# A change to a kernel

A Trainium2 kernel in raw Bass. Each change is traced through the code before it is run; then its result is given, and at the end why.

## The inputs

The reference program's inputs, by name, type and shape:

~~~text
x: float32 [32, 128, 32, 32]
L0_conv_gamma: float32 [128]
L0_conv_beta: float32 [128]
L0_conv_w_in: float32 [256, 128]
L0_conv_b_in: float32 [256]
L0_conv_w_ih: float32 [512, 256]
L0_conv_b_ih: float32 [512]
L0_conv_w_hh: float32 [512, 512]
L0_conv_b_hh: float32 [512]
L0_conv_w_out: float32 [128, 512]
L0_conv_b_out: float32 [128]
L1_attn_Wq: float32 [128, 128]
L1_attn_bq: float32 [128]
L1_attn_Wk: float32 [128, 128]
L1_attn_bk: float32 [128]
L1_attn_Wv: float32 [128, 128]
L1_attn_bv: float32 [128]
L1_attn_Wo: float32 [128, 128]
L1_attn_bo: float32 [128]
L1_attn_Ws: float32 [128, 1]
L1_attn_bs: float32 [1]
L1_ffn_gate_w: float32 [64, 128]
L1_ffn_gate_b: float32 [64]
L1_ffn_weight1: float32 [64, 129, 512]
L1_ffn_weight2: float32 [64, 513, 128]
~~~

## The kernel

This version passes the check below. Parts that the changes do not touch are left out, as marked.

~~~python
from contextlib import ExitStack
import concourse.bass as bass
from concourse import mybir
from concourse.alu_op_type import AluOpType as ALU
F32 = mybir.dt.float32
F16 = mybir.dt.float16
I32 = mybir.dt.int32
ACT = mybir.ActivationFunctionType
AX_X = mybir.AxisListType.X
B, C, L = 32, 128, 1024
GROUPS = 32
RIN, RH = 256, 512
KI, KH = RIN // 128, RH // 128
T = 8
NBLK = L // T
# ... lines 16 to 22 left out
LO_SCALE = 2.0 ** 12
NEG = -1.0e30
DECAY = 0.9048374180359595
SCALE = 1.0 / C ** 0.5
ACT_ID = ACT.Identity
class Chain:
    def __init__(self, eng, sem, base=0):
        self.eng, self.sem, self.base, self.n = eng, sem, base, 0
    def step(self, ins):
        self.n += 1
        ins.then_inc(self.sem, 1)
        self.eng.wait_ge(self.sem, self.base + self.n)
# ... lines 35 to 42 left out
    def sem(self, name):
        return self.ctx.enter_context(self.nc.semaphore(name))
def load_and_norm(nc, d, x_sb, scale_cb, shift_cb):
    NLOAD = 8
    PER = B // NLOAD
    with ExitStack() as ctx:
        st = Store(nc, ctx)
# ... lines 50 to 70 left out
        var_ready = st.sem("var_ready")
# ... lines 72 to 74 left out
        with nc.Block() as block:
# ... lines 76 to 90 left out
            def _(pool):
                nc.gpsimd.memset(half_neg[:], -0.5).then_inc(pow_ready, 1)
                pool.wait_ge(pow_ready, 1)
                pool.wait_ge(var_ready, 1)
                nc.gpsimd.tensor_tensor(gr[:], t2[:], half_neg[:], ALU.pow).then_inc(rstd_ready, 1)
                pool.wait_ge(var_ready, 2)
                nc.gpsimd.tensor_tensor(bn[:, 3:4], bn[:, 2:3], half_neg[:, 0:1], ALU.pow).then_inc(rstd_ready, 1)
            @block.vector
            def _(dve):
# ... lines 100 to 112 left out
                ch = Chain(dve, dve_step)
                v.tensor_copy(moments[:, 0, :], mv[:, :, 0]).then_inc(moments_ready, 1)
                ch.step(v.tensor_tensor(t1[:], mv[:, :, 0], mv[:, :, 0], ALU.mult))
                v.tensor_tensor(moments[:, 1, :], t1[:], mv[:, :, 1], ALU.add).then_inc(moments_ready, 1)
                dve.wait_ge(group_ready, 1)
                ch.step(v.tensor_copy(gn[:], ps_gn[:]))
                ch.step(v.tensor_tensor(t1[:], gn[:, 0, :], gn[:, 0, :], ALU.mult))
                ch.step(v.tensor_tensor(t1[:], gn[:, 1, :], t1[:], ALU.subtract))
                v.tensor_scalar(t2[:], t1[:], 1e-5, None, ALU.add).then_inc(var_ready, 1)
                dve.wait_ge(rstd_ready, 1)
                ch.step(v.tensor_tensor(t1[:], mv[:, :, 0], gn[:, 0, :], ALU.subtract))
                ch.step(v.tensor_tensor(vm[:], t1[:], gr[:], ALU.mult))
                ch.step(v.tensor_tensor(t1[:], gr[:], gr[:], ALU.mult))
                ch.step(v.tensor_tensor(t1[:], t1[:], mv[:, :, 1], ALU.mult))
                ch.step(v.tensor_reduce(bn[:, 0:1], vm[:], AX_X, ALU.add))
                ch.step(v.tensor_scalar(bn[:, 1:2], bn[:, 0:1], 1.0 / B, None, ALU.mult))
                ch.step(v.tensor_scalar(t2[:], vm[:], bn[:, 1:2], None, ALU.subtract))
                ch.step(v.tensor_tensor(t2[:], t2[:], t2[:], ALU.mult))
                ch.step(v.tensor_tensor(e2[:], t1[:], t2[:], ALU.add))
                ch.step(v.tensor_reduce(bn[:, 4:5], e2[:], AX_X, ALU.add))
                v.tensor_scalar(bn[:, 2:3], bn[:, 4:5], 1.0 / B, 1e-5, ALU.mult, ALU.add).then_inc(var_ready, 1)
                dve.wait_ge(rstd_ready, 2)
                dve.wait_ge(params_loaded, 48)
                ch.step(v.tensor_tensor(bn[:, 5:6], bn[:, 3:4], gamma[:], ALU.mult))
                ch.step(v.tensor_scalar(scale_cb[:], gr[:], bn[:, 5:6], None, ALU.mult))
                ch.step(v.tensor_tensor(t1[:], gn[:, 0, :], gr[:], ALU.mult))
                ch.step(v.tensor_scalar(t1[:], t1[:], bn[:, 1:2], bn[:, 5:6], ALU.add, ALU.mult))
                ch.step(v.tensor_scalar(shift_cb[:], t1[:], -1.0, beta[:, 0:1], ALU.mult, ALU.add))
def rnn_layer(nc, d, x_sb, scale_cb, shift_cb, ln_r, ln_mr, spikes):
    with ExitStack() as ctx:
        st = Store(nc, ctx)
        w_in = st.sb("w_in", [C, RIN])
        w_ih = st.sb("w_ih", [128, KI, RH])
        xg_all = st.sb("xg_all", [128, 2, T, KH, B])
        w_hh = xg_all[:].rearrange("p a t k b -> p (a t k b)").rearrange("p (k m) -> p k m", k=KH)
        b_in = st.sb("b_in", [128, KI])
        b_ih = st.sb("b_ih", [128, KH])
        b_hh = st.sb("b_hh", [128, KH])
        b_g = st.sb("b_g", [128, KH])
        b_out = st.sb("b_out", [C, 1])
        stat_w = st.sb("stat_w", [C, 2, 32])
        ws = st.sb("ws", [C, 1])
        bs = st.sb("bs", [B, 1])
        mean_w = st.sb("mean_w", [C, C])
        w_abs = st.sb("w_abs", [128, 4, 2])
        w_scale = st.sb("w_scale", [128, 2, 2])
        w_hi = st.sb("w_hi", [128, KH, RH], F16)
        w_lo = st.sb("w_lo", [128, KH, RH], F16)
        w_hi_s = st.sb("w_hi_s", [128, KH, RH], F16)
        o_hi = st.sb("o_hi", [128, KH, C], F16)
        o_lo = st.sb("o_lo", [128, KH, C], F16)
        o_hi_s = st.sb("o_hi_s", [128, KH, C], F16)
        ws_c = st.sb("ws_c", [C, 1])
        h_hi = [st.sb(f"h_hi{p}", [128, KH, T, B], F16) for p in range(2)]
        h_lo = [st.sb(f"h_lo{p}", [128, KH, T, B], F16) for p in range(2)]
        h = [st.sb(f"h_{s}", [128, 2, B]) for s in "ab"]
        hi4 = [st.sb(f"hi4_{s}", [128, 2, B], F16) for s in "ab"]
        xg = [xg_all[:, p] for p in range(2)]
        pre = [[st.sb(f"pre{s}{i}", [128, 2, B]) for i in range(2)] for s in "ab"]
        xn = st.sb("xn", [C, T, B])
        xn_s = st.sb("xn_s", [C, T, B])
        tz = st.sb("tz", [128, KI, T * B])
        w_out = tz[:].rearrange("p k n -> p (k n)").rearrange("p (k m) -> p k m", k=KH)
        inp = st.sb("inp", [128, KI, T * B])
        yb = st.sb("yb", [C, T, B])
        y = st.sb("y", [C, T, B])
        ysq = st.sb("ysq", [C, T, B])
        rows = st.sb("rows", [96, B, T])
        sm = st.sb("sm", [B, 3, T])
        ln_t = st.sb("ln_t", [B, 5, T])
        one8 = st.sb("one8", [B, T])
        cur = [st.sb(f"cur{p}", [B, T]) for p in range(2)]
        half_neg = st.sb("half_neg2", [B, T])
        mem = st.sb("mem", [B, 1])
        memp = st.sb("memp", [B, T])
        ps_h = [[st.ps(f"ps_h{s}{i}", [128, 512]) for i in range(2)] for s in "ab"]
        ps_xg = [st.ps(f"ps_xg{i}", [128, 2, T * B]) for i in range(2)]
        ps_z = st.ps("ps_z", [128, KI, T * B])
        ps_y = st.ps("ps_y", [128, 512])
        loaded = st.sem("rnn_loaded")
        setup = st.sem("rnn_setup")
        mean_ready = st.sem("mean_ready")
        psum_ready = [st.sem(f"psum_ready_{s}") for s in "ab"]
        pre_ready = [st.sem(f"pre_ready_{s}") for s in "ab"]
        hi_ready = [st.sem(f"hi_ready_{s}") for s in "ab"]
        h_ready = [st.sem(f"h_ready_{s}") for s in "ab"]
        hi4_ready = [st.sem(f"hi4_ready_{s}") for s in "ab"]
        lo_ready = [st.sem(f"lo_ready_{s}") for s in "ab"]
        w_step = st.sem("w_step")
        w_max = st.sem("w_max")
        rows_ready = st.sem("rows_ready")
        rows_moved = st.sem("rows_moved")
        xn_step = st.sem("xn_step")
        xn_ready = st.sem("xn_ready")
        z_ready = st.sem("z_ready")
        tz_ready = st.sem("tz_ready")
        inp_ready = st.sem("inp_ready")
        xgp_ready = st.sem("xgp_ready")
        xg_ready = st.sem("xg_ready")
        yp_ready = st.sem("yp_ready")
        yb_ready = st.sem("yb_ready")
        y_ready = st.sem("y_ready")
# ... lines 215 to 225 stand in the diff
        def tokens(g):
            return x_sb[:, :, bass.ds(g * T, T)].rearrange("c b l -> c l b")
        with nc.Block() as block:
            @block.sync
            def _(sp):
                for dst, name in ((w_in, "L0_conv_w_in"), (w_ih, "L0_conv_w_ih"),
                                  (b_in, "L0_conv_b_in"), (b_ih, "L0_conv_b_ih"),
                                  (b_hh, "L0_conv_b_hh"), (b_out, "L0_conv_b_out"), (ws, "L1_attn_Ws"),
                                  (mean_w, "c_mean")):
                    sp.dma_start(dst[:], d[name]).then_inc(loaded, 16)
                sp.dma_start(w_hh, d["L0_conv_w_hh"]).then_inc(loaded, 16)
                sp.dma_start(w_out, d["L0_conv_w_out"]).then_inc(loaded, 16)
                sp.dma_start(bs[:], d["L1_attn_bs"].partition_broadcast(B)).then_inc(loaded, 16)
                def move(g):
                    sp.wait_ge(rows_ready, g + 1)
                    if not isinstance(g, int) or g > 0:
                        sp.wait_ge(cur_ready, g)
                    for i in range(3):
                        sp.dma_start(sm[:, i, :], rows[32 * i:32 * i + 1, :, :]
                                     ).then_inc(rows_moved, 16)
                move(0)
                with sp.Fori(1, NBLK) as g:
                    move(g)
                sp.wait_ge(rows_moved, 48 * NBLK)
            def pe_inproj(pe, g):
                pe.wait_ge(xn_ready, g + 1)
                if not isinstance(g, int) or g > 0:
                    pe.wait_ge(inp_ready, g)
                for m in range(KI):
                    last = nc.tensor.matmul(ps_z[:, m, :], w_in[:, m * 128:(m + 1) * 128],
                                            xn[:].rearrange("c t b -> c (t b)"), start=(m == 0), stop=True,
                                            skip_group_check=True)
                last.then_inc(z_ready, 1)
            def pe_xgate(pe, g, m):
                if m == 0:
                    pe.wait_ge(inp_ready, g + 1)
                if m % 2 == 0 and (not isinstance(g, int) or g > 0):
                    pe.wait_ge(xg_ready, 2 * g - 1 + m // 2)
                for k in range(KI):
                    last = nc.tensor.matmul(ps_xg[m // 2][:, m % 2, :], w_ih[:, k, m * 128:(m + 1) * 128],
                                            inp[:, k, :], start=(m % 2 == 0 and k == 0), stop=(k == KI - 1),
                                            skip_group_check=True)
                if m % 2 == 1:
                    last.then_inc(xgp_ready, 1)
            def pe_yproj(pe, g, p, half):
                if half == 0 and after(g):
                    pe.wait_ge(rows_ready, g)
                for k in (2 * half, 2 * half + 1):
                    for n, (w, hx) in enumerate(((o_hi, h_hi), (o_lo, h_hi), (o_hi_s, h_lo))):
                        last = nc.tensor.matmul(ps_y[:, 0:T * B], w[:, k, :],
                                                hx[p][:, k].rearrange("q t b -> q (t b)"),
                                                start=(k == 0 and n == 0), stop=(k == KH - 1 and n == 2),
                                                skip_group_check=True)
                if half == 1:
                    last.then_inc(yp_ready, 1)
            def pe_stats(pe, g):
                pe.wait_ge(y_ready, g + 1)
                for i in range(2):
                    nc.tensor.matmul(ps_y[32 * i:32 * i + 32, 0:T * B], stat_w[:, i, :],
                                     y[:].rearrange("c t b -> c (t b)"), start=True, stop=True)
                pe.wait_ge(ysq_ready, g + 1)
                nc.tensor.matmul(ps_y[64:96, 0:T * B], stat_w[:, 0, :], ysq[:].rearrange("c t b -> c (t b)"),
                                 start=True, stop=True).then_inc(stp_ready, 1)
            def pe_block(pe, g, p, ahead1=True, ahead2=True, behind=True):
                for s in range(T):
                    i = s % 2
                    q, r = (p, s - 1) if s else (1 - p, T - 1)
                    def mm(half, ks, w, hx, first=False, last=False):
                        for k in ks:
                            for m in (2 * half, 2 * half + 1):
                                ins = nc.tensor.matmul(ps_h[half][i][:, (m % 2) * B:(m % 2 + 1) * B],
                                                       w[:, k, m * 128:(m + 1) * 128], hx[q][:, k, r, :],
                                                       start=(first and k == 0 and m % 2 == 0), stop=last,
                                                       skip_group_check=True)
                        if last:
                            ins.then_inc(psum_ready[half], 1)
                    lo_chunks, hi_chunks = (0, 1), (2, 3)
                    pe.wait_ge(hi_ready[0], g * T + s + 1)
                    for half in range(2):
                        mm(half, lo_chunks, w_hi, h_hi, first=True)
                        mm(half, lo_chunks, w_lo, h_hi)
                    pe.wait_ge(hi_ready[1], g * T + s + 1)
                    mm(0, hi_chunks, w_hi, h_hi)
                    mm(0, hi_chunks, w_lo, h_hi)
                    pe.wait_ge(lo_ready[0], g * T + s + 1)
                    mm(0, lo_chunks, w_hi_s, h_lo)
                    mm(1, lo_chunks, w_hi_s, h_lo)
                    pe.wait_ge(lo_ready[1], g * T + s + 1)
                    mm(0, hi_chunks, w_hi_s, h_lo, last=True)
                    mm(1, hi_chunks, w_hi, h_hi)
                    mm(1, hi_chunks, w_lo, h_hi)
                    mm(1, hi_chunks, w_hi_s, h_lo, last=True)
                    if s in (0, 1) and behind:
                        pe_yproj(pe, g - 1, 1 - p, s)
                    if s in (2, 3, 5, 6) and ahead1:
                        pe_xgate(pe, g + 1, (2, 3, 5, 6).index(s))
                    if s == 4 and behind:
                        pe_stats(pe, g - 1)
                    if s == 7 and ahead2:
                        pe_inproj(pe, g + 2)
            def act_z(act, g):
                act.wait_ge(z_ready, g + 1)
                if not isinstance(g, int) or g > 0:
                    act.wait_ge(inp_ready, g)
                for m in range(KI):
                    last = nc.scalar.activation(tz[:, m, :], ps_z[:, m, :], ACT.Tanh, bias=b_in[:, m:m + 1])
                last.then_inc(tz_ready, 1)
            def act_xg(act, g, p, half):
                act.wait_ge(xgp_ready, 2 * g + half + 1)
                for m in (2 * half, 2 * half + 1):
                    last = nc.scalar.activation(xg[p][:, :, m, :],
                                                ps_xg[half][:, m % 2, :].rearrange("q (t b) -> q t b", b=B),
                                                ACT_ID, bias=b_g[:, m:m + 1])
                last.then_inc(xg_ready, 1)
            def act_rows(act, g):
                act.wait_ge(stp_ready, g + 1)
                if not isinstance(g, int) or g > 0:
                    act.wait_ge(rows_moved, 48 * g)
                nc.scalar.copy(rows[:].rearrange("q b t -> q t b"),
                               ps_y[0:96, 0:T * B].rearrange("q (t b) -> q t b", b=B)).then_inc(rows_ready, 1)
            def act_y(act, g):
                act.wait_ge(yp_ready, g + 1)
                if after(g):
                    act.wait_ge(y_ready, g)
                nc.scalar.activation(yb[:], ps_y[:, 0:T * B].rearrange("c (t b) -> c t b", b=B), ACT_ID,
                                     bias=b_out[:, 0:1], scale=w_scale[:, 1, 1:2]).then_inc(yb_ready, 1)
            def act_block(act, g, p, ahead1=True, ahead2=True, behind=True):
                for s in range(T):
                    for half in range(2):
                        act.wait_ge(pre_ready[half], g * T + s + 1)
                        nc.scalar.activation(h_hi[p][:, 2 * half:2 * half + 2, s, :], pre[half][s % 2][:],
                                             ACT.Tanh).then_inc(hi_ready[half], 1)
                        nc.scalar.activation(h[half][:], pre[half][s % 2][:], ACT.Tanh).then_inc(h_ready[half], 1)
                    if s == 1 and behind:
                        act_y(act, g - 1)
                    if s == 3 and ahead1:
                        act_xg(act, g + 1, 1 - p, 0)
                    if s == 4 and behind:
                        act_rows(act, g - 1)
                    if s == 6 and ahead1:
                        act_xg(act, g + 1, 1 - p, 1)
                    if s == 7 and ahead2:
                        act_z(act, g + 2)
            def dve_inp(dve, g, m):
                if m == 0:
                    dve.wait_ge(tz_ready, g + 1)
                    if after(g):
                        dve.wait_ge(xgp_ready, 2 * g)
                ins = nc.vector.scalar_tensor_tensor(inp[:, m, :], ps_z[:, m, :], b_in[:, m:m + 1], tz[:, m, :],
# ... lines 375 to 399 stand in the diff
                    for half in range(2):
                        dve.wait_ge(psum_ready[half], g * T + s + 1)
                        nc.vector.scalar_tensor_tensor(
# ... lines 403 to 423 stand in the diff
                nc.gpsimd.tensor_tensor(xn_s[:], tokens(g), scale_cb[:].unsqueeze(1).to_broadcast([C, T, B]),
                                        ALU.mult).then_inc(xn_step, 1)
                pool.wait_ge(xn_step, g + 1)
                nc.gpsimd.tensor_tensor(xn[:], xn_s[:], shift_cb[:].unsqueeze(1).to_broadcast([C, T, B]),
                                        ALU.add).then_inc(xn_ready, 1)
            def pool_y(pool, g):
                pool.wait_ge(yb_ready, g + 1)
                if after(g):
                    pool.wait_ge(stp_ready, g)
                nc.gpsimd.tensor_tensor(y[:], yb[:], tokens(g), ALU.add).then_inc(y_ready, 1)
                pool.wait_ge(y_ready, g + 1)
# ... lines 435 to 444 stand in the diff
                ch.step(nc.gpsimd.tensor_tensor(ln_t[:, 4, :], dot, r, ALU.mult))
                if free:
                    pool.wait_ge(spk_ready, g - 1)
                nc.gpsimd.tensor_tensor(cur[p][:], ln_t[:, 4, :], bs[:, 0:1].to_broadcast([B, T]), ALU.add
                                        ).then_inc(cur_ready, 1)
            def pool_block(pool, g, p, ahead2=True, behind=True, behind2=True):
                if ahead2:
                    pool_xn(pool, g + 2)
                if behind:
                    pool_y(pool, g - 1)
                    pool_ln(pool, g - 1, 1 - p, behind2)
            FRONT, TAIL = 4, 2
            def run(eng, one):
                for g in range(FRONT):
                    one(eng, g, g % 2)
                with eng.Fori(0, (NBLK - FRONT - TAIL) // 2) as it:
                    for q in range(2):
                        one(eng, it * 2 + (FRONT + q), q)
                for g in range(NBLK - TAIL, NBLK):
                    one(eng, g, g % 2)
            def near(g, lo=0, hi=NBLK):
                return not isinstance(g, int) or lo <= g < hi
            @block.tensor
            def _(pe):
                pe.wait_ge(loaded, 16 * NLOADS)
                nc.tensor.matmul(ps_y[:, 0:1], mean_w[:], ws[:]).then_inc(mean_ready, 1)
                pe.wait_ge(setup, SETUP)
                pe_inproj(pe, 0)
                for m in range(KH):
                    pe_xgate(pe, 0, m)
                pe_inproj(pe, 1)
                run(pe, lambda e, g, p: pe_block(e, g, p, near(g + 1), near(g + 2), near(g - 1)))
                for half in range(2):
                    pe.wait_ge(lo_ready[half], L + 1)
                pe_yproj(pe, NBLK - 1, 1, 0)
                pe_yproj(pe, NBLK - 1, 1, 1)
                pe_stats(pe, NBLK - 1)
            @block.scalar
            def _(act):
                act.wait_ge(loaded, 16 * NLOADS)
                act.wait_ge(setup, SETUP)
                act_z(act, 0)
                act_xg(act, 0, 0, 0)
                act_xg(act, 0, 0, 1)
                act_z(act, 1)
                run(act, lambda e, g, p: act_block(e, g, p, near(g + 1), near(g + 2), near(g - 1)))
                act_y(act, NBLK - 1)
                act_rows(act, NBLK - 1)
            @block.vector
            def _(dve):
                v = nc.vector
                dve.wait_ge(loaded, 16 * NLOADS)
                v.tensor_reduce(w_abs[:, 0, 0:1], w_hh.rearrange("p k m -> p (k m)"), AX_X, ALU.max,
                                apply_absolute_value=True)
                v.tensor_reduce(w_abs[:, 0, 1:2], w_out.rearrange("p k m -> p (k m)"), AX_X, ALU.max,
                                apply_absolute_value=True).then_inc(w_max, 1)
                v.memset(mem[:], 0.0).then_inc(setup, 1)
                v.memset(half_neg[:], -0.5).then_inc(setup, 1)
                v.memset(one8[:], 1.0).then_inc(setup, 1)
                v.tensor_tensor(b_g[:], b_ih[:], b_hh[:], ALU.add).then_inc(setup, 1)
                for half in range(2):
                    ks = slice(2 * half, 2 * half + 2)
                    v.memset(h_hi[1][:, ks, T - 1, :], 0.0).then_inc(hi_ready[half], 1)
                    v.memset(h_lo[1][:, ks, T - 1, :], 0.0).then_inc(lo_ready[half], 1)
                dve.wait_ge(w_max, 2)
                ch = Chain(dve, w_step)
                ch.step(v.tensor_scalar(w_abs[:, 3, :], w_abs[:, 1, :], 1e-30, None, ALU.max))
                ch.step(v.tensor_scalar(w_abs[:, 2, :].bitcast(I32), w_abs[:, 3, :].bitcast(I32), 0x7F800000, None,
                                        ALU.bitwise_and))
                ch.step(v.reciprocal(w_abs[:, 3, :], w_abs[:, 2, :]))
                ch.step(v.tensor_scalar(w_scale[:, 0, :], w_abs[:, 3, :], W_TOP, None, ALU.mult))
                v.tensor_scalar(w_scale[:, 1, :], w_abs[:, 2, :], 1.0 / W_TOP, None, ALU.mult).then_inc(setup, 1)
                for i, (w, hi, lo, hi_s) in enumerate(((w_hh, w_hi, w_lo, w_hi_s), (w_out, o_hi, o_lo, o_hi_s))):
                    scale = w_scale[:, 0, i:i + 1]
                    ch.step(v.tensor_scalar(hi[:], w, scale, None, ALU.mult))
                    v.scalar_tensor_tensor(lo[:], w, scale, hi[:], ALU.mult, ALU.subtract).then_inc(setup, 1)
                    v.tensor_scalar(hi_s[:], hi[:], 1.0 / LO_SCALE, None, ALU.mult).then_inc(setup, 1)
                dve.wait_ge(mean_ready, 1)
                ch.step(v.tensor_tensor(ws_c[:], ws[:], ps_y[:, 0:1], ALU.subtract))
                v.memset(stat_w[:, 0, :], 1.0 / C).then_inc(setup, 1)
                v.tensor_copy(stat_w[:, 1, :], ws_c[:].to_broadcast([C, 32])).then_inc(setup, 1)
                dve.wait_ge(setup, SETUP)
# ... lines 527 to 537 stand in the diff
                nc.gpsimd.partition_all_reduce(w_abs[:, 1, :], w_abs[:, 0, :], 128, bass.bass_isa.ReduceOp.max
                                               ).then_inc(w_max, 1)
                pool.wait_ge(setup, SETUP)
                pool.wait_ge(loaded, 16 * NLOADS)
                pool_xn(pool, 0)
                pool_xn(pool, 1)
                run(pool, lambda e, g, p: pool_block(e, g, p, near(g + 2), near(g - 1), near(g - 2)))
                pool_y(pool, NBLK - 1)
                pool_ln(pool, NBLK - 1, 1)
def after(g, n=1):
    return not isinstance(g, int) or g >= n
def apart(eng, sem):
    eng.sem_inc(sem, 1)
def pipelined(eng, count, front, tail, one):
    for i in range(front):
        one(i, i // 2, i % 2)
    with eng.Fori(0, (count - front - tail) // 2) as it:
        for p in range(2):
            one(it * 2 + (front + p), it + front // 2, p)
    for i in range(count - tail, count):
        one(i, i // 2, i % 2)
def build_mask(nc, d, spikes, ln_r, ln_mr, mask, wvo, bvo):
    with ExitStack() as ctx:
        st = Store(nc, ctx)
        ones = st.sb("ones", [B, Q])
        key_bias = st.sb("key_bias", [Q, L])
        local_bias = st.sb("local_bias", [Q, L])
        tri = st.sb("tri", [Q, 2 * Q])
        wv_t = st.sb("wv_t", [C, C])
        wo = st.sb("wo", [C, C])
        bv = st.sb("bv", [C, 1])
        bv_cols = st.sb("bv_cols", [C, C])
        ps_n = st.ps("ps_n", [Q, 2, 512])
        ps_w = st.ps("ps_w", [C, 2, 512])
        loaded = st.sem("mask_loaded")
        ready = st.sem("mask_inputs_ready")
        counted = st.sem("counted")
        step = st.sem("mask_step")
        saved = st.sem("ln_saved")
        with nc.Block() as block:
            @block.sync
            def _(sp):
                for dst, name in ((tri, "c_tri"), (wv_t, "L1_attn_Wv"), (wo, "L1_attn_Wo"), (bv, "L1_attn_bv")):
                    sp.dma_start(dst[:], d[name]).then_inc(loaded, 16)
                sp.dma_start(d["s_ln"][0], ln_r[:]).then_inc(saved, 16)
                sp.dma_start(d["s_ln"][1], ln_mr[:]).then_inc(saved, 16)
                sp.wait_ge(saved, 32)
            @block.tensor
            def _(pe):
                pe.wait_ge(ready, 1)
                for h in range(2):
                    last = nc.tensor.matmul(ps_n[:, h, :], ones[:], spikes[:, h * 512:(h + 1) * 512])
                last.then_inc(counted, 1)
                pe.wait_ge(loaded, 64)
                nc.tensor.matmul(ps_w[:, 0, 0:C], wv_t[:], wo[:])
                pe.wait_ge(ready, 2)
                nc.tensor.matmul(ps_w[:, 1, 0:C], bv_cols[:], wo[:]).then_inc(counted, 1)
            @block.vector
            def _(dve):
                v = nc.vector
                v.memset(ones[:], 1.0).then_inc(ready, 1)
                dve.wait_ge(loaded, 64)
                v.tensor_copy(bv_cols[:], bv[:, 0:1].to_broadcast([C, C])).then_inc(ready, 1)
                dve.wait_ge(counted, 1)
                ch = Chain(dve, step)
                ch.step(v.tensor_scalar(key_bias[:], ps_n[:].rearrange("p a b -> p (a b)"), 0.5, NEG,
                                        ALU.is_lt, ALU.mult))
                ch.step(v.tensor_copy(local_bias[:], key_bias[:]))
                ch.step(v.memset(local_bias[:].rearrange("p (a b) -> p a b", b=STRIDE)[:, :, 0], NEG))
                ch.step(v.memset(local_bias[:, 0:FIRST], NEG))
                for i in range(NQ):
                    lo = 0 if i else Q
                    v.tensor_tensor(mask[:, i, lo:2 * Q], tri[:, lo:2 * Q],
                                    local_bias[:, (i - 1) * Q + lo:(i + 1) * Q], ALU.add)
                    v.tensor_copy(mask[:, i, 2 * Q:2 * Q + FIRST], key_bias[:, 0:FIRST])
                    v.tensor_copy(mask[:, i, 2 * Q + FIRST:],
                                  key_bias[:].rearrange("p (a b) -> p a b", b=STRIDE)[:, 1:, 0])
                dve.wait_ge(counted, 2)
                v.tensor_copy(wvo[:], ps_w[:, 0, 0:C])
                v.tensor_copy(bvo[:], ps_w[:, 1, 0:C])
def attention(nc, d, x_sb, mask, wvo, bvo):
    NK = 2 * Q + NG
    LAG_T, LAG_V = 2, 3
    with ExitStack() as ctx:
        st = Store(nc, ctx)
# ... lines 623 to 664 left out
        with nc.Block() as block:
# ... lines 666 to 797 left out
            def dve_ln(dve, b):
# ... lines 799 to 801 left out
                nc.vector.tensor_tensor(xr[:], xb(b), r_b[:], ALU.mult).then_inc(xr_ready, 1)
            def dve_values(dve, b, p, piece):
                dve.wait_ge(proj_done, 7 * b + 5 + piece)
                if piece < 2:
                    nc.vector.tensor_tensor(vt[p][:, 4 * piece:4 * piece + 4, :],
                                            ps_p[piece][:].rearrange("q (i c) -> q i c", c=C),
                                            bvo[:].unsqueeze(1).to_broadcast([Q, 4, C]), ALU.add
                                            ).then_inc(v_evac, 1)
                else:
                    nc.vector.tensor_tensor(vg[p][:], ps_p[0][0:NG, 0:C], bvo[0:NG, :], ALU.add).then_inc(v_evac, 1)
            def dve_mask(dve, b, p, i):
# ... lines 813 to 818 left out
                nc.vector.tensor_tensor_reduce(pr[i % 4][:, lo:NK], ps_s[i % 2][:, lo:NK], mask[:, i, lo:NK], 1.0,
                                               -3.0e38, ALU.add, ALU.max, mx[:, c:c + 1]).then_inc(masked, 1)
                dve.wait_ge(masked, n + 1)
                nc.vector.tensor_scalar(nm[:, c:c + 1], mx[:, c:c + 1], -SCALE, None, ALU.mult).then_inc(nm_ready, 1)
            def dve_norm(dve, b, p, i):
# ... lines 824 to 826 left out
                ch = Chain(dve, norm_step, n * 2)
                ch.step(nc.vector.reciprocal(rden[:, c:c + 1], den[:, c:c + 1]))
                ch.step(nc.vector.scalar_tensor_tensor(rv[:, c:c + 1], mx[:, c:c + 1], NEG / 2, rden[:, c:c + 1],
                                                       ALU.is_gt, ALU.mult))
                nc.vector.tensor_scalar(pr[i % 4][:, lo:NK], pr[i % 4][:, lo:NK], rv[:, c:c + 1], None, ALU.mult
                                        ).then_inc(p_ready, 1)
            def dve_out(dve, b, h):
                dve.wait_ge(pv_done, b * NQ + 4 * h + 4)
                xs = xb(b)[:, h * 512:(h + 1) * 512]
                nc.vector.scalar_tensor_tensor(xs, ps_o[h][:], bo[:, 0:1], xs, ALU.add, ALU.add).then_inc(o_added, 1)
# ... lines 837 to 863 left out
            def _(pool):
                def prepare(b, p):
# ... lines 866 to 868 left out
                    nc.gpsimd.tensor_tensor(ln[:], xr[:], mr_b[:], ALU.subtract).then_inc(ln_ready, 1)
# ... lines 870 to 895 left out
def route(nc, d, x_sb, pooled):
    NP = B // 2
    GONE = -3.0e38
    with ExitStack() as ctx:
        st = Store(nc, ctx)
# ... lines 901 to 910 left out
        ln_t = st.sb("ln_ch", [C, L])
# ... lines 912 to 949 left out
        with nc.Block() as block:
# ... lines 951 to 980 left out
            def pe_logits(pe, b, half, p):
                if p == 0 and after(half):
                    pe.wait_ge(lg_ready, half)
                for h in range(2):
                    pe.wait_ge(lnt_ready, 2 * b + 1 + h)
                    last = nc.tensor.matmul(ps_l[h][E * p:E * p + E, :], gate_w[:], ln_t[:, h * 512:(h + 1) * 512])
# ... lines 987 to 1023 left out
            def dve_stats(dve, b):
# ... lines 1025 to 1032 left out
                nc.vector.tensor_scalar(ve[:], mv[:, :, 1], 1e-5, None, ALU.add).then_inc(ve_ready, 1)
            def dve_norm(dve, b, p4):
                dve.wait_ge(rs_ready, b + 1)
                for h in range(2):
                    for i in range(4 * h, 4 * h + 4):
                        last = nc.vector.tensor_scalar(ln[p4][:, i, :], ps_t[h][:, (i % 4) * C:(i % 4 + 1) * C],
                                                       mv[:, i, 0:1], rs[:, i:i + 1], ALU.subtract, ALU.mult)
# ... lines 1040 to 1049 left out
            def dve_weights(dve, j):
# ... lines 1051 to 1053 left out
                nc.vector.scalar_tensor_tensor(wt[:], wt[:], GONE, ex[:], ALU.is_equal, ALU.mult
# ... lines 1055 to 1076 left out
            def act_lnt(act, b):
                for h in range(2):
# ... lines 1079 to 1081 left out
                    nc.scalar.copy(ln_t[:, h * 512:(h + 1) * 512], ps_u[h][:]).then_inc(lnt_ready, 1)
# ... lines 1083 to 1158 left out
        st = Store(nc, ctx)
# ... lines 1160 to 1273 left out
def combine(nc, d, x_sb, out):
    NP = B // 2
    with ExitStack() as ctx:
        st = Store(nc, ctx)
# ... lines 1278 to 1284 left out
        with nc.Block() as block:
# ... lines 1286 to 1308 left out
            def _(dve):
                def one(j, half, jp):
                    for q in range(2):
                        for h in range(2):
# ... lines 1313 to 1315 left out
                            nc.vector.tensor_tensor(xs, ps[4 * jp + k][:], xs, ALU.add).then_inc(added, 1)
# ... lines 1317 to 1326 left out
        st = Store(nc, ctx)
# ... lines 1328 to 1355 left out
    ch = np.arange(C)
# ... lines 1357 to 1401 left out
~~~

## The check

Each version is built for the chip and then run in the instruction-level simulator with its race detector on. The run must end, and the outputs must be finite and agree with the reference within bounds. A version can fail by a data race, a semaphore race, a deadlock, NaN or inf, wrong values, a read of memory that it has not written, or a refusal by the build. The simulator fills memory that was never written with NaN and refuses most reads of bytes that still belong to an earlier tile.

## Change 1, to the kernel above

~~~diff
--- before.py
+++ after.py
@@ -215,11 +215,12 @@
         ysq_ready = st.sem("ysq_ready")
         y_stored = st.sem("y_stored")
         stp_ready = st.sem("stp_ready")
+        var_ready = st.sem("var_ready")
         sm_ready = st.sem("sm_ready")
-        var_step = st.sem("var_step")
         ln_step = st.sem("ln_step")
         cur_ready = st.sem("cur_ready")
-        lif_step = st.sem("lif_step")
+        memp_ready = st.sem("memp_ready")
+        mem_ready = st.sem("mem_ready")
         spk_ready = st.sem("spk_ready")
         NLOADS = 11
         SETUP = 11
@@ -375,25 +376,24 @@
                                                      ALU.add, ALU.subtract)
                 if m == KI - 1:
                     ins.then_inc(inp_ready, 1)
-            def dve_var(dve, g):
-                dve.wait_ge(rows_moved, 48 * g + 48)
-                ch = Chain(dve, var_step, g * 2)
-                ch.step(nc.vector.tensor_tensor(ln_t[:, 0, :], sm[:, 0, :], sm[:, 0, :], ALU.mult))
-                ch.step(nc.vector.tensor_tensor(ln_t[:, 1, :], sm[:, 2, :], ln_t[:, 0, :], ALU.subtract))
+            def dve_guard(dve, g):
+                dve.wait_ge(var_ready, g + 1)
                 nc.vector.tensor_scalar(ln_t[:, 2, :], ln_t[:, 1, :], 0.0, 1e-5, ALU.max, ALU.add
                                         ).then_inc(sm_ready, 1)
-            def dve_lif(dve, g, p, s):
+            def dve_decay(dve, g, p, s):
                 if s == 0:
                     dve.wait_ge(cur_ready, g + 1)
-                ch = Chain(dve, lif_step, (g * T + s) * 2)
-                ch.step(nc.vector.scalar_tensor_tensor(memp[:, s:s + 1], mem[:], DECAY, cur[p][:, s:s + 1],
-                                                       ALU.mult, ALU.add))
-                ch.step(nc.vector.scalar_tensor_tensor(mem[:], memp[:, s:s + 1], 1.0, memp[:, s:s + 1],
-                                                       ALU.is_lt, ALU.mult))
+                if s or after(g):
+                    dve.wait_ge(mem_ready, g * T + s)
+                nc.vector.scalar_tensor_tensor(memp[:, s:s + 1], mem[:], DECAY, cur[p][:, s:s + 1], ALU.mult, ALU.add
+                                               ).then_inc(memp_ready, 1)
+            def dve_reset(dve, g, s):
+                dve.wait_ge(memp_ready, g * T + s + 1)
+                nc.vector.scalar_tensor_tensor(mem[:], memp[:, s:s + 1], 1.0, memp[:, s:s + 1],
+                                               ALU.is_lt, ALU.mult).then_inc(mem_ready, 1)
                 if s == T - 1:
                     nc.vector.tensor_scalar(spikes[:, bass.ds(g * T, T)], memp[:], 1.0, None, ALU.is_ge
                                             ).then_inc(spk_ready, 1)
-                    dve.wait_ge(spk_ready, g + 1)
             def dve_block(dve, g, p, ahead1=True, behind=True, behind2=True):
                 dve.wait_ge(xg_ready, 2 * g + 2)
                 for s in range(T):
@@ -403,21 +403,25 @@
                             pre[half][s % 2][:].rearrange("q m b -> q (m b)"), ps_h[half][s % 2][:, 0:2 * B],
                             w_scale[:, 1, 0:1], xg[p][:, s, 2 * half:2 * half + 2, :].rearrange("q m b -> q (m b)"),
                             ALU.mult, ALU.add).then_inc(pre_ready[half], 1)
+                    dve.wait_ge(hi_ready[1], g * T + s + 2)
                     for half in range(2):
-                        ks = slice(2 * half, 2 * half + 2)
-                        dve.wait_ge(hi_ready[half], g * T + s + 2)
-                        nc.vector.tensor_scalar(hi4[half][:], h_hi[p][:, ks, s, :], LO_SCALE, None, ALU.mult
-                                                ).then_inc(hi4_ready[half], 1)
-                        dve.wait_ge(h_ready[half], g * T + s + 1)
+                        if half == 1:
+                            dve.wait_ge(h_ready[1], g * T + s + 1)
+                        nc.vector.tensor_scalar(hi4[half][:], h_hi[p][:, 2 * half:2 * half + 2, s, :], LO_SCALE, None,
+                                                ALU.mult).then_inc(hi4_ready[half], 1)
+                    for half in range(2):
                         dve.wait_ge(hi4_ready[half], g * T + s + 1)
-                        nc.vector.scalar_tensor_tensor(h_lo[p][:, ks, s, :], h[half][:], LO_SCALE, hi4[half][:],
-                                                       ALU.mult, ALU.subtract).then_inc(lo_ready[half], 1)
+                        nc.vector.scalar_tensor_tensor(h_lo[p][:, 2 * half:2 * half + 2, s, :], h[half][:], LO_SCALE,
+                                                       hi4[half][:], ALU.mult, ALU.subtract
+                                                       ).then_inc(lo_ready[half], 1)
+                    if behind2:
+                        dve_decay(dve, g - 2, p, s)
                     if s in (0, 1) and ahead1:
                         dve_inp(dve, g + 1, s)
+                    if s == T - 1 and behind:
+                        dve_guard(dve, g - 1)
                     if behind2:
-                        dve_lif(dve, g - 2, p, s)
-                    if s == 7 and behind:
-                        dve_var(dve, g - 1)
+                        dve_reset(dve, g - 2, s)
             def pool_xn(pool, g):
                 if not isinstance(g, int) or g > 0:
                     pool.wait_ge(z_ready, g)
@@ -435,10 +439,13 @@
                 nc.gpsimd.tensor_tensor(ysq[:], y[:], y[:], ALU.mult).then_inc(ysq_ready, 1)
                 nc.gpsimd.tensor_copy(tokens(g), y[:]).then_inc(y_stored, 1)
             def pool_ln(pool, g, p, free=True):
+                pool.wait_ge(rows_moved, 48 * g + 48)
+                mean, dot, square = sm[:, 0, :], sm[:, 1, :], sm[:, 2, :]
+                r = ln_t[:, 3, :]
+                ch = Chain(pool, ln_step, g * 3)
+                ch.step(nc.gpsimd.tensor_tensor(ln_t[:, 0, :], mean, mean, ALU.mult))
+                nc.gpsimd.tensor_tensor(ln_t[:, 1, :], square, ln_t[:, 0, :], ALU.subtract).then_inc(var_ready, 1)
                 pool.wait_ge(sm_ready, g + 1)
-                mean, dot = sm[:, 0, :], sm[:, 1, :]
-                r = ln_t[:, 3, :]
-                ch = Chain(pool, ln_step, g * 2)
                 ch.step(nc.gpsimd.tensor_tensor(r, ln_t[:, 2, :], half_neg[:], ALU.pow))
                 nc.gpsimd.tensor_tensor(ln_r[:, bass.ds(g * T, T)], r, one8[:], ALU.mult)
                 nc.gpsimd.tensor_tensor(ln_mr[:, bass.ds(g * T, T)], mean, r, ALU.mult)
@@ -527,11 +534,11 @@
                 dve_inp(dve, 0, 0)
                 dve_inp(dve, 0, 1)
                 run(dve, lambda e, g, p: dve_block(e, g, p, near(g + 1), near(g - 1), near(g - 2)))
-                for s in range(T):
-                    dve_lif(dve, NBLK - 2, 0, s)
-                dve_var(dve, NBLK - 1)
-                for s in range(T):
-                    dve_lif(dve, NBLK - 1, 1, s)
+                dve_guard(dve, NBLK - 1)
+                for g in (NBLK - 2, NBLK - 1):
+                    for s in range(T):
+                        dve_decay(dve, g, g % 2, s)
+                        dve_reset(dve, g, s)
             @block.gpsimd
             def _(pool):
                 pool.wait_ge(w_max, 1)
~~~

### Trace

1. The diff in order.
 - Semaphores: `var_step` and `lif_step` go; `var_ready`, `memp_ready` and `mem_ready` arrive.
 - `dve_var` becomes `dve_guard`: it waits `var_ready` and writes `ln_t[:, 2]` from `ln_t[:, 1]`.
 - `dve_lif` splits into `dve_decay` (writes a `memp` column) and `dve_reset` (writes `mem`, then `spikes` at s=7). The wait `spk_ready >= g+1` is dropped.
 - `dve_block`: both `hi4` writes come first, then both `h_lo` writes. The waits on `hi_ready[0]` and `h_ready[0]` go. Decay precedes `dve_inp`, and the guard precedes the reset.
 - `pool_ln`: Pool forms mean² in `ln_t[:, 0]` and the variance in `ln_t[:, 1]`; the chain base becomes `g * 3`.
 - The tail runs `dve_guard(127)`, then decay and reset for blocks 126 and 127.

2. Counts. NBLK = 1024/8 = 128. Each `pool_ln` has three `ch.step` calls (mean², pow, dot·r), so the base is 0 for g=0, 3 for g=1 and 381 for g=127; this matches `g * 3`. `var_ready` and `sm_ready` rise once per g, and guard and Pool both wait g+1. `memp_ready` and `mem_ready` rise eight times per g, reaching 1024. At g=0, s=0 decay skips the `mem_ready` wait; `mem` comes from `v.memset(mem[:], 0.0)`, followed by `dve.wait_ge(setup, SETUP)`. At g=1, s=0 decay wants 8, the eight resets of g=0. At g=127, s=7 it wants 1023, which reset s=6 supplies. Each new semaphore has one incrementing engine.

3. Is `sm` or `ln_t` read before it is written or overwritten too soon? Pool waits `rows_moved >= 48*g + 48`, so all three 16-count DMAs of move(g) have landed. The next move waits `cur_ready`, after Pool's reads. `ln_t[:, 0]` is stepped before the subtraction reads it. `ln_t[:, 1]` reaches VectorE through `var_ready`; its rewrite comes after Pool saw `sm_ready` for the preceding g. `ln_t[:, 2]` is rewritten by guard(g+1) only after `var_ready >= g+2`, and Pool had already waited for the pow step. All operands are SBUF, legal for Pool, and each partition's data stays with its own core. No open access is left here.

4. Does `hi4[0]` or `h_lo[0]` read unfinished ScalarE output? ScalarE issues, per s, `h_hi` half 0, `h[0]`, `h_hi` half 1, `h[1]`. The setup memset gives `hi_ready[1]` one count, so `hi_ready[1] >= g*T+s+2` means the third activation of this s has finished. The Trainium skill, in its PSUM page, calls the ScalarE queue strict FIFO, so the first two precede it. `h[1]` has its own wait before `hi4[1]`, ahead of its use. Each `h_lo` waits on its own `hi4_ready` at g*T+s+1. Rewrites of `h` and `hi4` at s+1 follow `psum_ready`, which PE raises only after `lo_ready` of both halves. These orders hold.

5. Can the new positions deadlock? At block g, s=0, decay(g-2) wants `cur_ready >= g-1`. That comes from `pool_ln(g-2)` in Pool block g-1, which wants `sm_ready >= g-1` from guard(g-2), issued at VectorE block g-1, s=7. The `dve_inp(g+1)` that now sits behind decay is not needed by that Pool work: `pool_xn(g+1)` wants `z_ready >= g+1`, from `pe_inproj(g)`, which needs only inp of g-1. For g=2, decay(0) wants `cur_ready` 1, from guard(0) in block 1.

6. Guard(g-1) at s=7 wants `var_ready >= g`. Pool gets there after `rows_moved 48*g`, which follows `act_rows(g-1)` at ScalarE s=4 and PE's stats at s=4. None of these needs VectorE's s=7 guard or reset. `pool_xn(g+2)`, ahead on Pool, wants `pe_inproj(g+1)`, done in PE block g-1. The free wait in `pool_ln(g-1)` is `spk_ready >= g-2`, from spikes(g-3) in VectorE block g-1. In the tail, guard(127) precedes decay(126), and `pool_ln(126)` was served by guard(126) at block 127, s=7. No cycle appears.

7. Is the membrane recurrence ordered? Decay(s) waits for reset(s-1) through `mem_ready`; reset(s) waits for decay(s) through `memp_ready`, which covers the read of `memp` and the overwrite of `mem`. Spikes at s=7 reads all eight `memp` columns, the last confirmed by the wait in front of that reset. The arithmetic is unchanged.

8. What did the dropped `spk_ready >= g+1` protect? Spikes reads `memp`; the next decay, s=0, writes `memp[:, 0:1]` on the same engine. In the main loop a `pre` instruction stands between, its `pre_ready` leads to ScalarE, and VectorE waits `hi_ready[1]`, so spikes has finished by FIFO order. In the tail, after spikes(126), decay(127, 0) waits `cur_ready >= 128` and `mem_ready >= 1016`. The first comes from `pool_ln(127)`, which required only `spk_ready >= 126`; the second was raised before spikes(126). No semaphore covers this pair.

9. Is that uncovered pair a fault? It is a read followed by a write on one engine, not a read after write. The Trainium skill's VectorE page says the next op does not start until the 8-stage pipe empties, with an exception for instructions that are not held; its staleness measurements concern a later read of an earlier write. The later decay also streams a single element, behind a spikes op of eight whose inputs are taken first. The data result is safe on an in-order datapath; a detector demanding a semaphore even here would object. This is the residual risk. Spikes(125) to decay(126, 0) is the same case with guard(127) between.

10. Other reads of `cur[p]`: `pool_ln(g)` waits `spk_ready >= g-1`, hence spikes(g-2), the same-parity user. Spikes stands behind all eight decays, so the rewrite of `cur[p]` is ordered. The name `var_ready` also occurs in `load_and_norm`, whose ExitStack has closed by then; no printed line refuses a reuse.

11. Weighing: counts, handovers and progress all close. The riskiest new access is decay(127, 0) writing `memp[:, 0:1]` after spikes(126), closed by VectorE's in-order execution of a read before a write rather than by a semaphore. The forecast is a pass, with a data race as the main alternative.

Verdict before the run: it passes the check (chance of passing: 66 in 100).

### Result

The version failed with a data race.

~~~text
RaceCondition: Single-core race (core 0)
WRITE(memp) without proper synchronization with prior op READ(memp) which is DVE instruction #8812, but this WRITE is only synchronized with DVE instructions through #8811.
Prior Instruction I-5899 : DVE TensorScalarPtr out=[dt.float32@spikes_set+1000:[[1024, 32], [1, 8]]] in=[dt.float32@memp_set:[[8, 32], [1, 8]], 1] op0=AluOpType.is_ge reverse0=False op1=AluOpType.bypass reverse1=False apply_transpose=False is_tensor_scalar_addr=False is_scalar_tensor_tensor=False is_tensor_tensor_scan=False negate_second_output=False  update:S[spk_ready]++1
Current Instruction I-5904 : DVE TensorScalarPtr wait:S[mem_ready]>=1008 out=[dt.float32@memp_set:[[8, 32], [1, 1]]] in=[dt.float32@mem_set:[[1, 32], [1, 1]], 0.9048374180359595, dt.float32@cur0_set:[[8, 32], [1, 1]]] op0=AluOpType.mult reverse0=False op1=AluOpType.add reverse1=False apply_transpose=False is_tensor_scalar_addr=False is_scalar_tensor_tensor=True is_tensor_tensor_scan=False negate_second_output=False  update:S[memp_ready]++1
~~~

## Trying a fix

Steps 8 and 9 found this uncovered pair. I-5899, DVE #8812, is spikes(125), columns 1000 to 1007; I-5904, waiting `mem_ready` >= 1008, is decay(126, 0). DVE is known only through #8811. Restoring the dropped `spk_ready` wait covers both tail handovers.

~~~diff
--- before.py
+++ after.py
@@ -395,4 +395,5 @@
                     nc.vector.tensor_scalar(spikes[:, bass.ds(g * T, T)], memp[:], 1.0, None, ALU.is_ge
                                             ).then_inc(spk_ready, 1)
+                    dve.wait_ge(spk_ready, g + 1)
             def dve_block(dve, g, p, ahead1=True, behind=True, behind2=True):
                 dve.wait_ge(xg_ready, 2 * g + 2)
~~~

The wait follows the instruction that supplies its count, so it cannot block progress: spikes(g) raises `spk_ready` to g+1. Decay(126, 0) and decay(127, 0) then follow completed reads of `memp`, and the next increment comes after the wait. No allocation changes. The remaining risk is a second race later in the tail or in a following phase that the stop at I-5904 hid; the printed `mem`, `ln_t` and `cur` handovers close, so a pass is likely. Chance of passing: 93 in 100.

The patched version passed the check.

The run confirms that with the wait back no further race or wrong value shows; it was on the simulator, not on a chip. The patch cures the fault by a true order in both tail handovers. It takes back the removal of that wait, also in the main loop, where `hi_ready[1]` already covered the pair. A wait for `spk_ready >= g` in `dve_decay` at s=0 would serve too, with the guard or `pre` issued ahead of it; that was not run.

## Why change 1 failed

Under this detector a write after a read on VectorE needs a wait or an explicit drain that covers the reader; the message reports such a pair. Before the change, `dve.wait_ge(spk_ready, g + 1)` made VectorE see each spikes op finish before the next block wrote `memp`, in the loop and in the tail alike.

A chip would likely not be harmed: the Trainium skill's PSUM page gives VectorE a strict FIFO queue, and its VectorE page measures staleness for a read after a write.

The trace in hindsight. Step 9 went wrong: "The data result is safe on an in-order datapath; a detector demanding a semaphore even here would object." It argued for the chip, whereas the check runs a race detector, and step 11 then counted that argument as closing the access. Step 9 also passed over the reported pair as "the same case with guard(127) between", without noting that decay(126, 0) waits on nothing that guard(127) signals. A VectorE wait on VectorE's own increment was being dropped, which should have made every later overwrite of `memp` suspect.

The pair of step 8 is a second gap under the same rule. In the patched version VectorE waits for `spk_ready >= 127` right after spikes(126), which closes it. The counts of step 2, the progress argument of steps 5 and 6 and the main-loop order in step 8 hold on recount.

To carry over. When a change drops an engine's wait on its own semaphore, check every later overwrite of what the guarded op reads and every later access to what it writes, including in the epilogue, where the loop's cross-engine waits are absent. Under this detector an uncovered write after a read on VectorE fails, whatever the queue order.
